# A change to a kernel

A Trainium2 kernel in raw Bass. Each change is traced through the code before it is run; then its result is given, and at the end why.

## The inputs

From the reference program:

~~~python
kernel_name = 'mk_seq_postln_d2_jaxref_r4_19a700'
~~~

The reference program's inputs, by name, type and shape:

~~~text
L0_attn_x: float32 [4, 2048, 256]
L0_attn_Wqkvg: float32 [1024, 256]
L0_attn_bqkvg: float32 [1024]
L0_attn_wave_frequency: float32 [16]
L0_attn_wave_damping: float32 [16]
L0_attn_wave_phase: float32 [16]
L0_attn_field_coupling: float32 [16, 16]
L0_attn_Wout: float32 [256, 256]
L0_attn_bout: float32 [256]
L0_ffn_sim_matrix: float32 [256, 16]
L0_ffn_gates: float32 [16]
L0_ffn_q_proj: float32 [16, 256, 64]
L0_ffn_k_proj: float32 [16, 256, 64]
L0_ffn_v_proj: float32 [16, 256, 64]
L0_ffn_o_proj: float32 [16, 64, 256]
L1_attn_W_in: float32 [256, 1024]
L1_attn_conv_w: float32 [512, 1, 4]
L1_attn_conv_b: float32 [512]
L1_attn_W_x: float32 [512, 32]
L1_attn_W_dt: float32 [512, 512]
L1_attn_b_dt: float32 [512]
L1_attn_A_log: float32 [16]
L1_attn_D: float32 [512]
L1_attn_W_out: float32 [512, 256]
L1_ffn_router_indices: int32 [512, 2]
L1_ffn_routing_weights: float32 [512, 8]
L1_ffn_gate_up_proj: float32 [8, 256, 512]
L1_ffn_gate_up_proj_bias: float32 [8, 512]
L1_ffn_down_proj: float32 [8, 256, 256]
L1_ffn_down_proj_bias: float32 [8, 256]
~~~

## The kernel

This version passes the check below. Parts that the changes do not touch are left out, as marked.

~~~python
import math
from contextlib import ExitStack
import concourse.bass as bass
from concourse import mybir
F32 = mybir.dt.float32
F32R = mybir.dt.float32r
BF16 = mybir.dt.bfloat16
I32 = mybir.dt.int32
ALU = mybir.AluOpType
ACT = mybir.ActivationFunctionType
AX = mybir.AxisListType
P = 128
BATCH, SEQ, D = 4, 2048, 256
TILES = SEQ // P
CHUNK = 512
CHUNKS = SEQ // CHUNK
# ... lines 17 to 19 left out
LAST = FIELD - 2
EXPERTS, EHD = 16, 64
QKV = 3 * EHD
# ... lines 23 to 27 left out
HALF = SEQ // 2
def build_program(nc, t, out):
    kpad = nc.dram_tensor("kernel_rows", (HEADS, 640), F32).ap()
    x2_dram = nc.dram_tensor("x_after_layer0", (BATCH, SEQ, D), F32).ap()
    x2T_dram = nc.dram_tensor("xT_after_layer0", (BATCH, D, SEQ), F32).ap()
    bc_dram = nc.dram_tensor("bc_rows", (2 * STATE, SEQ), F32).ap()
    top = ExitStack()
    with top:
        def tile(stack, name, shape, dt=F32):
            return stack.enter_context(nc.sbuf_tensor(name, shape, dt))
        sems = {}
        def sem(name):
            if name not in sems:
                sems[name] = top.enter_context(nc.semaphore(name))
            return sems[name]
# ... lines 43 to 47 left out
        def bank(i, n=1):
            return PS[:, i * CHUNK:(i + n) * CHUNK]
# ... lines 50 to 121 left out
def layer0(nc, t, out, top, tile, sem, sems, clear, bank, ident, ones, half_pow, layer_norm, kpad, x2_dram,
           x2T_dram):
    with ExitStack() as L:
# ... lines 125 to 127 left out
        wo = [tile(L, "wo_" + part, [P, EXPERTS * EHD // P, D], F32R) for part in ("hi", "lo")]
# ... lines 129 to 137 left out
        xT = tile(L, "xT", [P, KC, SEQ])
        with ExitStack() as s:
# ... lines 140 to 155 left out
            wo_in = tile(s, "wo_in", [P, EXPERTS * EHD // P, D])
# ... lines 157 to 308 left out
def wave_branch(nc, t, b, s, tile, sem, bank, ident, tok, xT, wqkvg, bq, bg_half, bout, wout, toep, cct,
                layer_norm):
    qg = tile(s, "qg", [P, KC, SEQ])
# ... lines 312 to 321 left out
    with nc.Block() as block:
# ... lines 323 to 358 left out
        def _(dve):
# ... lines 360 to 364 left out
            for u, (c, n) in enumerate(units):
                w, at = u % 2, slice(n * CHUNK, (n + 1) * CHUNK)
# ... lines 367 to 371 left out
                dve.scalar_tensor_tensor(qg[:, c, at], tmp[:, w, 4, :], 1.0, qf[:, 0, :], ALU.add, ALU.mult)
# ... lines 373 to 384 left out
                    reverse(c, FIELD // P - 1)
    tr, trc, cv, cvc, fcr = (sem(n) for n in ("dep_tr", "dep_copied", "conv_ready", "conv_copied", "field_ready"))
    wd, mm, su = sem("wave_done"), sem("wout_ready"), sem("wout_used")
    ln1 = layer_norm("ln1", s, tok, xT)
    with nc.Block() as block:
        @block.tensor
        def _(pe):
            for sc in range(4):
                for c in range(KC):
                    last = pe.transpose(bank(sc)[:, c * P:(c + 1) * P], conv[:, c, sc * P:(sc + 1) * P], ident[:, :])
                last.then_inc(tr, 1)
            pe.wait_ge(trc, 4)
            for c in range(KC):
                steps = [(0, 0)] + [(e, sc) for sc in range(1, 4) for e in range(2)] + [(1, 0)]
                for q, (e, sc) in enumerate(steps):
                    for j in range(4):
                        h = c * 8 + 2 * j + e
                        last = pe.matmul(bank(4 + c)[32 * j:32 * j + 32, sc * P:FIELD], dpad[:, sc, h, :],
                                         toep[:, h, 0:FIELD - sc * P], start=(q == 0), stop=(q == len(steps) - 1),
                                         tile_position=(0, 32 * j))
                last.then_inc(cv, 1)
            pe.wait_ge(cvc, KC)
            for m in range(KC):
                for k in range(KC):
                    last = pe.matmul(bank(6 + m), cct[:, k, m * P:(m + 1) * P], conv[:, k, :],
                                     start=(k == 0), stop=(k == KC - 1))
                last.then_inc(fcr, 1)
            for i in range(TILES):
                pe.wait_ge(wd, i // 4 + 1)
                if i >= 6:
                    pe.wait_ge(su, i - 5)
                for k in range(KC):
                    last = pe.matmul(bank(i % 6)[:, 0:D],
                                     qg[:, k, i * P:(i + 1) * P], wout[:, k, :], start=(k == 0), stop=(k == KC - 1))
                last.then_inc(mm, 1)
                if i in (10, 14):
                    ln1.transpose(pe, (i - 10) // 4)
            ln1.transpose(pe, 2)
            ln1.transpose(pe, 3)
        @block.scalar
        def _(act):
            for c in range(KC):
                act.wait_ge(cv, c + 1)
                act.activation(conv[:, c, :], bank(4 + c), ACT.Copy).then_inc(cvc, 1)
            for g in range(TILES // 4):
                ln1.copy(act, g)
        @block.gpsimd
        def _(pool):
            for g in range(TILES // 4):
                ln1.root(pool, g)
        @block.vector
        def _(dve):
            for sc in range(4):
                dve.wait_ge(tr, sc + 1)
                src = bank(sc)[:, 0:D].rearrange("p (j e d) -> p j e d", e=2, d=HD)
                dst = dpad[:, sc, :, :].rearrange("p (j e) c -> p j e c", e=2)
                dve.tensor_copy(dst[:, :, 0, 0:HD], src[:, :, 0, :])
                dve.tensor_copy(dst[:, :, 1, HD:2 * HD], src[:, :, 1, :]).then_inc(trc, 1)
            for m in range(KC):
                dve.wait_ge(fcr, m + 1)
                dve.tensor_copy(lastg[:, m:m + 1], bank(6 + m)[:, LAST:LAST + 1])
                dve.tensor_tensor(qg[:, m, 0:LAST + 1], qg[:, m, 0:LAST + 1], bank(6 + m)[:, 0:LAST + 1], ALU.mult)
            dve.drain()
            for n in range(CHUNKS):
                at = slice(max(LAST + 1, n * CHUNK), (n + 1) * CHUNK)
                for m in range(KC):
                    op = dve.tensor_scalar(qg[:, m, at], qg[:, m, at], lastg[:, m:m + 1], None, ALU.mult)
                op.then_inc(wd, 1)
            for g in range(TILES // 4):
                for i in range(4 * g, 4 * g + 4):
                    dve.wait_ge(mm, i + 1)
                    dve.tensor_tensor(tok[:, i, :], tok[:, i, :], bank(i % 6)[:, 0:D], ALU.add).then_inc(su, 1)
                ln1.statistics(dve, g)
                if g:
                    ln1.scale(dve, g - 1)
            ln1.scale(dve, TILES // 4 - 1)
def head_mixture(nc, t, b, s, tile, sem, bank, ident, half_pow, tok, xT, wmoh, wo, simn, gate_sig, causal, ident_bf,
                 layer_norm, x2_dram, x2T_dram):
    rw = tile(s, "rw", [P, TILES, EXPERTS])
    attn = tile(s, "attn", [P, TILES, EHD])
# ... lines 465 to 471 stand in the diff
        top8 = tile(g, "top8", [P, TILES, 8])
        best = tile(g, "best", [P, TILES])
        ss, rs = tile(g, "ss", [P, TILES]), tile(g, "rs", [P, TILES])
        sq = tile(g, "sq", [P, 2, D])
        sr, sp_, lr, le, lx = (sem(n) for n in ("norm_sums", "norm_root", "logits_mm", "logits", "logits_exp"))
        with nc.Block() as block:
            @block.tensor
            def _(pe):
                for i in range(TILES):
                    for k in range(KC):
                        last = pe.matmul(bank(0, 4)[:, i * P:(i + 1) * P], xT[:, k, i * P:(i + 1) * P],
                                         simn[:, k, :], start=(k == 0), stop=(k == KC - 1))
                last.then_inc(lr, 1)
            @block.scalar
            def _(act):
                for i in range(TILES):
                    if i >= 2:
                        act.wait_ge(sr, i - 1)
                    act.activation(sq[:, i % 2, :], tok[:, i, :], ACT.Square, accum_out=ss[:, i:i + 1])\
                       .then_inc(sr, 1)
                act.wait_ge(le, 1)
                act.activation(ex[:, :, :], lg[:, :, :], ACT.Exp).then_inc(lx, 1)
            @block.gpsimd
            def _(pool):
                pool.wait_ge(sr, TILES)
                pool.tensor_tensor(rs[:, :], ss[:, :], half_pow[:, :], ALU.pow).then_inc(sp_, 1)
            @block.vector
            def _(dve):
                def wide(a):
                    return a.unsqueeze(2).broadcast_to([P, TILES, EXPERTS])
                dve.wait_ge(sp_, 1)
                dve.tensor_scalar(rs[:, :], rs[:, :], 1e-12, None, ALU.max)
                dve.drain()
                dve.reciprocal(rs[:, :], rs[:, :])
                dve.drain()
                dve.wait_ge(lr, 1)
                dve.tensor_tensor(lg[:, :, :], bank(0, 4).rearrange("p (i e) -> p i e", e=P)[:, :, 0:EXPERTS],
                                  wide(rs[:, :]), ALU.mult)
                dve.drain()
                dve.tensor_tensor(lg[:, :, :], lg[:, :, :],
                                  gate_sig[:, :].unsqueeze(1).broadcast_to([P, TILES, EXPERTS]), ALU.subtract)\
                   .then_inc(le, 1)
                dve.drain()
                for i in range(TILES):
                    dve.max(top8[:, i, :], lg[:, i, :])
                dve.drain()
                dve.tensor_copy(best[:, :], top8[:, :, 0])
                dve.drain()
                dve.memset(top8[:, :, 2:8], -3e38)
                dve.drain()
                for i in range(TILES):
                    dve.match_replace(rep[:, i, :], top8[:, i, :], lg[:, i, :], 1e30)
                dve.drain()
                dve.tensor_scalar(fb[:, :, :], rep[:, :, :], 1e29, None, ALU.is_gt)
                dve.tensor_scalar(best[:, :], best[:, :], 0.0, None, ALU.is_le)
                dve.drain()
                dve.tensor_tensor(fb[:, :, :], fb[:, :, :], wide(best[:, :]), ALU.mult)
                dve.wait_ge(lx, 1)
                dve.scalar_tensor_tensor(ex[:, :, :], lg[:, :, :], 0.0, ex[:, :, :], ALU.is_gt, ALU.mult)
                dve.drain()
                dve.tensor_tensor(ex[:, :, :], ex[:, :, :], fb[:, :, :], ALU.add)
                dve.drain()
                dve.tensor_reduce(ss[:, :], ex[:, :, :], AX.X, ALU.add)
                dve.drain()
                dve.reciprocal(ss[:, :], ss[:, :])
                dve.drain()
                dve.tensor_tensor(rw[:, :, :], ex[:, :, :], wide(ss[:, :]), ALU.mult)
    with ExitStack() as g:
        acc = tile(g, "acc", [P, 2, 4, QKV])
        acc2 = tile(g, "acc2", [P, 2, QKV])
        qk = tile(g, "qk", [P, 2, 2, 2, EHD])
        xhi, xlo = (tile(g, n, [P, 2, KC, P], F32R) for n in ("xhi", "xlo"))
        SLABS = EXPERTS * QKV // CHUNK
        pr, pa, pu, au, qr, qt, qc, ql, hi, lo = (sem(n) for n in (
            "slab_ready", "weighed_by_act", "slab_used", "acc_used", "qk_ready", "qk_tr", "qk_hi_ready", "qk_lo_ready",
            "x_hi_ready", "x_lo_ready"))
        def expert_slab(e):
            return ((e + 1) * QKV - 1) // CHUNK
        def expert(e):
            return bank(0, SLABS)[:, e * QKV:(e + 1) * QKV]
        with nc.Block() as block:
# ... lines 553 to 558 stand in the diff
                        pool.wait_ge(pr, SLABS * (i - 1))
                    pool.tensor_tensor(xlo[:, i % 2, :, :], xT[:, :, i * P:(i + 1) * P],
                                       xhi[:, i % 2, :, :].bitcast(F32), ALU.subtract).then_inc(lo, 1)
            @block.tensor
            def _(pe):
                def flip(i):
                    pe.wait_ge(qr, i + 1)
                    if i >= 2:
                        pe.wait_ge(ql, i - 1)
                    for w in range(2):
                        last = pe.transpose(bank(6 + i % 2)[:, w * P:(w + 1) * P],
                                            qk[:, i % 2, w, :, :].rearrange("p r d -> p (r d)"), ident[:, :])
                    last.then_inc(qt, 1)
                passes = [(x, part, k) for x, part in ((xhi, 0), (xhi, 1), (xlo, 0)) for k in range(KC)]
                for i in range(TILES):
                    pe.wait_ge(lo, i + 1)
                    for j in range(SLABS):
                        if i and j < 2:
                            pe.wait_ge(pa, 4 * (i - 1) + 3 + j)
                        if i and j:
                            pe.wait_ge(pu, (SLABS - 1) * (i - 1) + j)
                        for q, (x, part, k) in enumerate(passes):
                            last = pe.matmul(bank(j), x[:, i % 2, k, :],
                                             wmoh[part][:, k, j * CHUNK:(j + 1) * CHUNK],
                                             start=(q == 0), stop=(q == len(passes) - 1))
                        last.then_inc(pr, 1)
                    if i:
                        flip(i - 1)
                flip(TILES - 1)
            @block.vector
            def _(dve):
                def low_parts(i):
                    at = slice(i * P, (i + 1) * P)
# ... lines 592 to 598 stand in the diff
                        if e == 4 or expert_slab(e) > expert_slab(e - 1):
                            dve.wait_ge(pr, SLABS * i + expert_slab(e) + 1)
                        if e == 4:
                            dve.wait_ge(pa, 4 * i + 4)
                        if e % 4 == 0:
                            dve.drain()
                        op = dve.scalar_tensor_tensor(acc[:, i % 2, e % 4, :], expert(e), rw[:, i, e:e + 1],
                                                      acc[:, i % 2, e % 4, :], ALU.mult, ALU.add)
                        done = (e + 1) * QKV // CHUNK - e * QKV // CHUNK
                        if done:
                            op.then_inc(pu, done)
                    dve.drain()
                    dve.tensor_tensor(acc2[:, :, :], acc[:, i % 2, 0:2, :], acc[:, i % 2, 2:4, :], ALU.add).then_inc(au, 1)
                    dve.drain()
                    if i >= 2:
                        dve.wait_ge(qt, i - 1)
                    dve.tensor_tensor(v[:, i, 0:EHD], acc2[:, 0, 2 * EHD:QKV], acc2[:, 1, 2 * EHD:QKV], ALU.add)
                    twice = [acc2[:, j, 0:2 * EHD].rearrange("p (w d) -> p w d", d=EHD).unsqueeze(2)
                             .broadcast_to([P, 2, 2, EHD]) for j in range(2)]
                    dve.tensor_tensor(qk[:, i % 2, :, :, :], twice[0], twice[1], ALU.add).then_inc(qr, 1)
                    if i >= 2:
                        low_parts(i - 2)
                low_parts(TILES - 2)
                low_parts(TILES - 1)
            @block.scalar
            def _(act):
                def round_x(i):
                    if i >= 2:
                        act.wait_ge(pr, SLABS * (i - 1))
                    act.activation(xhi[:, i % 2, :, :], xT[:, :, i * P:(i + 1) * P], ACT.Copy).then_inc(hi, 1)
                def weigh(i):
                    if i >= 2:
                        act.wait_ge(au, i - 1)
                    for e in range(4):
                        if e in (0, 2):
                            act.wait_ge(pr, SLABS * i + expert_slab(e) + 1)
                        act.activation(acc[:, i % 2, e, :], expert(e), ACT.Copy, scale=rw[:, i, e:e + 1]).then_inc(pa, 1)
                def round_qk(i):
                    act.wait_ge(qt, i + 1)
                    act.activation(q_parts[:, i * P:(i + 1) * P], bank(6 + i % 2)[:, 0:P], ACT.Copy)
                    act.activation(k_hi2[:, i * P:(i + 1) * P], bank(6 + i % 2)[:, P:2 * P], ACT.Copy)\
                       .then_inc(qc, 1)
                round_x(0)
                round_x(1)
                for i in range(TILES):
                    weigh(i)
                    if i + 2 < TILES:
                        round_x(i + 2)
                    if i:
                        round_qk(i - 1)
                round_qk(TILES - 1)
    with ExitStack() as g:
        prob = tile(g, "prob", [P, 2, SEQ])
        probT = tile(g, "probT", [P, 2, CHUNK])
        mx, den = tile(g, "mx", [P, TILES, CHUNKS]), tile(g, "den", [P, TILES, CHUNKS])
        mneg, dsum = tile(g, "mneg", [P, TILES]), tile(g, "dsum", [P, TILES])
        scale = 1.0 / math.sqrt(EHD)
        sr, mr, pr, tr, tc, pv, ou = (sem(n) for n in (
            "scores_ready", "max_ready", "probs_ready", "probs_tr", "probs_copied", "pv_done", "attn_used"))
        chunks = [(i, c, min(CHUNK, (i + 1) * P - c * CHUNK)) for i in range(TILES)
                  for c in range(-(-(i + 1) * P // CHUNK))]
        first = {i: min(n for n, x in enumerate(chunks) if x[0] == i) for i in range(TILES)}
        first[TILES] = len(chunks)
        with nc.Block() as block:
            @block.sync
            def _(sp):
                sp.dma_start(xT[:, :, :], t["xT"][(b + 1) % BATCH].rearrange("(k p) n -> p k n", p=P))\
                  .then_inc(sem("next_xT"), 16)
                sp.wait_ge(sem("next_xT"), 16)
            @block.tensor
            def _(pe):
                def scores(i):
                    tile_q = slice(i * P, (i + 1) * P)
                    for n in range(first[i], first[i + 1]):
                        _, c, keys = chunks[n]
                        if i and c < first[i] - first[i - 1]:
                            pe.wait_ge(pr, first[i - 1] + c + 1)
# ... lines 676 to 682 stand in the diff
                                             stop=True)
                        last.then_inc(sr, 1)
                def values(n):
                    i, c, keys = chunks[n]
                    pe.wait_ge(tc, n + 1)
                    if c == 0 and i >= 2:
                        pe.wait_ge(ou, i - 1)
                    for j in range(keys // P):
                        a = c * (CHUNK // P) + j
                        last = pe.matmul(bank(6 + i % 2)[:, 0:P], probT[:, n % 2, j * P:(j + 1) * P],
                                         v[:, a, :], start=(a == 0), stop=(a == i))
                    last.then_inc(pv, 1)
                scores(0)
                for i in range(TILES):
                    if i + 1 < TILES:
                        scores(i + 1)
                    for n in range(first[i], first[i + 1]):
                        _, c, keys = chunks[n]
                        pe.wait_ge(pr, n + 1)
                        if n >= 2:
                            pe.wait_ge(tc, n - 1)
                        for j in range(keys // P):
                            a = c * CHUNK + j * P
                            last = pe.transpose(bank(4 + n % 2)[:, j * P:(j + 1) * P], prob[:, i % 2, a:a + P],
                                                ident[:, :])
                        last.then_inc(tr, 1)
                        if n:
                            values(n - 1)
                values(len(chunks) - 1)
            @block.vector
            def _(dve):
                def maximum(i):
                    for n in range(first[i], first[i + 1]):
                        _, c, keys = chunks[n]
                        dve.wait_ge(sr, n + 1)
                        dve.reduce_max(mx[:, i, c:c + 1], bank(c)[:, 0:keys], axis=AX.X)
                    dve.drain()
                    top = mx[:, i, 0:1]
                    if first[i + 1] - first[i] > 1:
                        top = mneg[:, i:i + 1]
                        dve.reduce_max(top, mx[:, i, 0:first[i + 1] - first[i]], axis=AX.X)
                        dve.drain()
                    dve.tensor_scalar(mneg[:, i:i + 1], top, -scale, None, ALU.mult).then_inc(mr, 1)
                def result(i):
                    dve.wait_ge(pr, first[i + 1])
                    dve.reduce_sum(dsum[:, i:i + 1], den[:, i, 0:first[i + 1] - first[i]], axis=AX.X)
                    dve.drain()
                    dve.reciprocal(dsum[:, i:i + 1], dsum[:, i:i + 1])
                    dve.drain()
                    dve.wait_ge(pv, first[i + 1])
                    dve.tensor_scalar(attn[:, i, :], bank(6 + i % 2)[:, 0:EHD], dsum[:, i:i + 1], None, ALU.mult)\
                       .then_inc(ou, 1)
                maximum(0)
                for i in range(TILES):
                    if i + 1 < TILES:
                        maximum(i + 1)
                    for n in range(first[i], first[i + 1]):
                        keys = chunks[n][2]
                        dve.wait_ge(tr, n + 1)
                        if n >= 2:
                            dve.wait_ge(pv, n - 1)
                        dve.tensor_copy(probT[:, n % 2, 0:keys], bank(4 + n % 2)[:, 0:keys]).then_inc(tc, 1)
                        if i and n == first[i]:
                            result(i - 1)
                result(TILES - 1)
            @block.scalar
            def _(act):
                for i in range(TILES):
                    act.wait_ge(mr, i + 1)
                    for n in range(first[i], first[i + 1]):
                        _, c, keys = chunks[n]
                        act.activation(prob[:, i % 2, c * CHUNK:c * CHUNK + keys], bank(c)[:, 0:keys], ACT.Exp,
                                       bias=mneg[:, i:i + 1], scale=scale, accum_out=den[:, i, c:c + 1])\
                           .then_inc(pr, 1)
    heads.close()
    with ExitStack() as g:
        x2T = tile(g, "x2T_out", [P, KC, SEQ])
        mix = tile(g, "mix", [P, 2, EXPERTS, EHD])
        mix_hi, mix_lo = (tile(g, n, [P, 2, 8, P], F32R) for n in ("mix_hi", "mix_lo"))
        mr, tr, th, tc, yr, yu, st = (sem(n) for n in (
# ... lines 763 to 765 left out
        with nc.Block() as block:
# ... lines 767 to 778 left out
            def _(pool):
                for i in range(TILES):
                    if i >= 2:
                        pool.wait_ge(tr, 2 * i - 2)
                    pool.tensor_tensor(mix[:, i % 2, :, :],
                                       attn[:, i, :].unsqueeze(1).broadcast_to([P, EXPERTS, EHD]),
                                       rw[:, i, :].unsqueeze(2).broadcast_to([P, EXPERTS, EHD]), ALU.mult)\
# ... lines 786 to 856 left out
def layer1(nc, t, out, top, tile, sem, sems, clear, bank, ident, ones, layer_norm, x2_dram, x2T_dram, bc_dram):
    with ExitStack() as L:
        kept = tile(L, "kept", [P, MOE_TOK // P, D])
        with ExitStack() as W:
# ... lines 861 to 868 left out
            bc3 = tile(W, "bc3", [P, SEQ], BF16)
            tok = tile(W, "tok1", [P, TILES, D])
            xT = tile(W, "x2T", [P, KC, SEQ])
# ... lines 872 to 914 left out
def state_space(nc, b, s, tile, sem, bank, ident, tok, xT, w_in, w_dt, w_x, w_out, cw, cb, bdt, dskip, a_neg, pick, bc3,
                x2_dram, x2T_dram, bc_dram, kept, layer_norm, out):
    LATE = TILES // 2
    u = tile(s, "u", [P, KI, SEQ])
    dt = tile(s, "dt", [P, KI, SEQ])
    dtu = tile(s, "dtu", [P, KI, SEQ])
    with ExitStack() as g:
# ... lines 922 to 933 left out
        rest = dtu[0:2 * STATE, KI - 1, HALF:SEQ]
        bc_bank, dt_bank = [4, 6], [6, 4, 6, 4, 0, 2, 4, 6]
        with nc.Block() as block:
# ... lines 937 to 1040 left out
            def _(dve):
# ... lines 1042 to 1055 left out
                def split_bc(half):
                    at = slice(half * HALF, (half + 1) * HALF)
                    dve.wait_ge(bcc, half + 1)
                    dve.tensor_copy(bc3[0:32, at], bc[:, :])
                    dve.drain()
                    dve.tensor_tensor(rest, bc[:, :], bc3[0:32, at], ALU.subtract)
# ... lines 1062 to 1064 left out
                    dve.tensor_copy(bc3[32:64, at], mid[:, :])
                    dve.tensor_tensor(bc3[64:96, at], rest, mid[:, :], ALU.subtract).then_inc(bs, 1)
# ... lines 1067 to 1071 left out
                def softplus(v):
                    half, m = units[v]
                    at = slice(half * HALF, (half + 1) * HALF)
                    dve.wait_ge(ln, 2 * v + 2)
                    dve.scalar_tensor_tensor(dt[:, m, at], bank(dt_bank[v], 2), bdt[:, m:m + 1], dtu[:, m, at],
                                             ALU.add, ALU.max).then_inc(du, 1)
                    dve.drain()
                    dve.tensor_tensor(dtu[:, m, at], dt[:, m, at], u[:, m, at], ALU.mult)
# ... lines 1080 to 1102 left out
    with ExitStack() as g:
# ... lines 1104 to 1113 left out
        last = len(units) - 1
# ... lines 1115 to 1130 left out
        with nc.Block() as block:
            @block.tensor
            def _(pe):
                def spread(row, half, at, ready):
                    for j in range(2):
                        op = pe.matmul(bank(at + j), pick[:, row, :],
# ... lines 1137 to 1162 left out
            def _(sp):
# ... lines 1164 to 1168 left out
                for v, (r, n) in enumerate(units):
                    at = where(r)[2]
# ... lines 1171 to 1177 left out
                    sp.dma_start(c_sb[:, v % 3, :], bc_dram[N + n, at].partition_broadcast(P)).then_inc(cl[v % 3], 16)
            @block.scalar
            def _(act):
                def decay(v):
                    r, n = units[v]
                    m, _, at = where(r)
# ... lines 1184 to 1187 left out
                    act.activation(decay_at(v), dt[:, m, at], ACT.Exp, scale=a_neg[:, n:n + 1]).then_inc(dr, 1)
# ... lines 1189 to 1201 left out
            def _(pool):
                def times_u(v):
                    p = on_pool.index(v)
                    m, _, at = where(units[v][0])
                    pool.wait_ge(bl[p % 2], 16 * (p // 2 + 1))
                    pool.tensor_tensor(bu_at[p % 2], bu_at[p % 2], dtu[:, m, at], ALU.mult).then_inc(bp, 1)
# ... lines 1208 to 1216 left out
            def _(dve):
                def times_u(v):
                    r, n = units[v]
                    m, _, at = where(r)
                    dve.wait_ge(br, spread_upto(v))
                    dve.tensor_tensor(b_bank(v), dtu[:, m, at], b_bank(v), ALU.mult).then_inc(bd, 1)
# ... lines 1223 to 1239 left out
                def collect_y(r):
                    m, _, at = where(r)
                    dve.wait_ge(yr, N * (r + 1))
                    dve.scalar_tensor_tensor(dt[:, m, at], u[:, m, at], dskip[:, m:m + 1], bank(Y, 2), ALU.mult,
# ... lines 1244 to 1252 left out
    with ExitStack() as g:
# ... lines 1254 to 1260 left out
        with nc.Block() as block:
# ... lines 1262 to 1305 left out
            def _(dve):
                def gate(u):
                    n, h = units[u]
                    at = slice(n * CHUNK, (n + 1) * CHUNK)
# ... lines 1310 to 1314 left out
                    dve.tensor_tensor(dt[:, 2 * h:2 * h + 2, at], dt[:, 2 * h:2 * h + 2, at], th[:, u % 2, :, :],
# ... lines 1316 to 1345 left out
            def _(sp):
# ... lines 1347 to 1349 left out
                for n in range(CHUNKS):
                    at = slice(n * CHUNK, (n + 1) * CHUNK)
                    sp.wait_ge(pr, 2 * n + 2)
                    sp.dma_start(xT[:, :, at],
                                 x2T_dram[(b + BATCH - 1) % BATCH].rearrange("(k p) n -> p k n", p=P)[:, :, at])\
# ... lines 1355 to 1370 left out
    two = tile(s, "two", [1, P])
# ... lines 1372 to 1486 left out
def _layout(x):
# ... lines 1488 to 1492 left out
    return {
# ... lines 1494 to 1506 left out
        "Wo": g("L0_ffn_o_proj").reshape(EXPERTS * EHD, D),
# ... lines 1508 to 1523 left out
def kernel(**inputs):
# ... lines 1525 to 1533 left out
    out = nc.dram_tensor("out", (BATCH, SEQ, D), F32, kind="ExternalOutput").ap()
# ... lines 1535 to 1537 left out
~~~

## The check

Each version is built for the chip and then run in the instruction-level simulator with its race detector on. The run must end, and the outputs must be finite and agree with the reference within bounds. A version can fail by a data race, a semaphore race, a deadlock, NaN or inf, wrong values, a read of memory that it has not written, or a refusal by the build. The simulator fills memory that was never written with NaN and refuses most reads of bytes that still belong to an earlier tile. The race detector takes semaphore waits and drains, with what follows from them, as order. Queue order serves between TensorE's matmuls and transposes, except in the row-tile case below; on another engine it does not order a compute instruction's write after an earlier compute instruction's read, whatever the distance. It also counts as data races, when nothing orders them, two engines on one PSUM bank and 32-partition quadrant, reads included; two matmuls from different row tiles of one tiling mode into one bank and quadrant; and two Pool instructions in which different Q7 cores both read or both write the same 16 partitions, the cores being counted from each operand's start partition. A wait on an engine's compute instruction covers its earlier compute instructions. Most reads of SBUF or PSUM bytes last written under another tensor's name are refused, padding included.

## Change 1, to the kernel above

~~~diff
--- before.py
+++ after.py
@@ -465,7 +465,7 @@
     heads = s.enter_context(ExitStack())
     q_parts = tile(heads, "q_parts", [P, SEQ], F32R)
     k_hi2 = tile(heads, "k_hi2", [P, SEQ], F32R)
-    k_lo = tile(heads, "k_lo", [EHD, SEQ], F32R)
+    k_lo = tile(heads, "k_lo", [P, SEQ], F32R)
     v = tile(heads, "v", [P, TILES, P])
     with ExitStack() as g:
         lg, ex, fb, rep = (tile(g, n, [P, TILES, EXPERTS]) for n in ("lg", "ex", "fb", "rep"))
@@ -553,6 +553,7 @@
             @block.gpsimd
             def _(pool):
                 pool.memset(v[:, :, EHD:P], 0.0)
+                pool.memset(k_lo[EHD:P, :].bitcast(F32), 0.0)
                 for i in range(TILES):
                     pool.wait_ge(hi, i + 1)
                     if i >= 2:
@@ -592,7 +593,7 @@
                     dve.wait_ge(qc, i + 1)
                     dve.tensor_tensor(q_parts[EHD:P, at], bank(6 + i % 2)[EHD:P, 0:P], q_parts[EHD:P, at].bitcast(F32),
                                       ALU.subtract)
-                    dve.tensor_tensor(k_lo[:, at], bank(6 + i % 2)[0:EHD, P:2 * P], k_hi2[0:EHD, at].bitcast(F32),
+                    dve.tensor_tensor(k_lo[0:EHD, at], bank(6 + i % 2)[0:EHD, P:2 * P], k_hi2[0:EHD, at].bitcast(F32),
                                       ALU.subtract).then_inc(ql, 1)
                 for i in range(TILES):
                     for e in range(4, EXPERTS):
@@ -676,7 +677,7 @@
                         at = slice(c * CHUNK, c * CHUNK + keys)
                         pe.matmul(bank(c)[:, 0:keys], q_parts[:, tile_q], k_hi2[:, at], start=True, stop=False)
                         diagonal = n == first[i + 1] - 1
-                        last = pe.matmul(bank(c)[:, 0:keys], q_parts[0:EHD, tile_q], k_lo[:, at], start=False,
+                        last = pe.matmul(bank(c)[:, 0:keys], q_parts[:, tile_q], k_lo[:, at], start=False,
                                          stop=not diagonal)
                         if diagonal:
                             last = pe.matmul(bank(c)[:, keys - P:keys], ident_bf[:, :], causal[:, :], start=False,
~~~

### Trace

1. The hunks, in order.
- Hunk 1: `k_lo` grows from `[EHD, SEQ]` (64 partitions) to `[P, SEQ]`, still `F32R`.
- Hunk 2: a new Pool `memset` of `k_lo[EHD:P, :].bitcast(F32)`, partitions 64 to 127, 2048 columns, no semaphore.
- Hunk 3: the DVE write in `low_parts` names `k_lo[0:EHD, at]`; `ql` unchanged.
- Hunk 4: the second scores matmul into `bank(c)` takes `q_parts[:, tile_q]` and `k_lo[:, at]`, so K goes from 64 to 128.

2. Space. The row is 2048 × 4 = 8192 bytes per partition before and after, and the allocator reserves a tile's bytes on all 128 partitions whatever its partition count. Nothing grows and no address moves.

3. Memset legality. Is the operand allowed on Pool? It is in SBUF, starts at partition 64, spans 64 partitions and has a 4-byte dtype. The destination is written as `F32` while the matmul reads it as `F32R`. The other producers in this block, `xhi`, `xlo`, `q_parts`, `k_hi2` and `k_lo[0:EHD]`, write through the `F32R` view and use `.bitcast(F32)` only for reads, so this write is of a new kind. Whether the build demands that the producer of a float32r matmul operand write that dtype, the Trainium skill does not say. The value is 0.0, all-zero bits, so no rounding question arises for the data. The question stays open as a build risk that the printed lines neither show nor exclude.

4. Pool neighbours. The check flags two Pool instructions in which different cores both write the same 16 partitions, cores counted from each operand's start partition. Before the new line stands `pool.memset(v[:, :, EHD:P], 0.0)`: start partition 0, so partitions 64 to 79 fall to core 4. The new memset starts at 64, so partitions 64 to 79 fall to core 0, 80 to 95 to core 1 against core 5, 96 to 111 to core 2 against 6, 112 to 127 to core 3 against 7. Both instructions write, and no wait or drain stands between them: the first carries no `then_inc`. The rule speaks of partitions, not bytes, so the tensors being `v` and `k_lo` does not lift it. The condition is met.

5. The following neighbour. Trip i = 0 runs `pool.wait_ge(hi, 1)`, then `pool.tensor_tensor(xlo[:, 0, :, :], ...)`, writing 128 partitions from start 0, partitions 64 to 127 by cores 4 to 7. `hi` comes from `round_x(0)` on ScalarE, which waits on nothing from Pool. So the new memset is not ordered before this write either. The Trainium skill, GPSIMD Engine Reference, warns that consecutive Pool instructions are no barrier between cores: a core starts the next instruction once its own share ends. Trip i = 1 waits `hi >= 2`, also free of Pool. Trip i = 2 adds `pr >= 6`; that follows `pe.wait_ge(lo, 1)`, which covers the earlier memsets, and so does trip 15 with `pr >= 84`. Two further unordered pairs exist, at i = 0 and 1. Before the change every printed Pool write in this block began at partition 0, so the cores matched.

6. Earlier owners of the bytes. Partitions 64 to 127 of `k_lo` are first touched by a write, at the head of a new block; the earlier block's tiles `lg`, `ex` lie in a later allocation. The memset reads nothing, so no stale read occurs.

7. Hunk 3. `k_lo[0:EHD, at]` equals the old `k_lo[:, at]`: 64 partitions × 128 columns, `at` = 0:128 for i = 0 and 1920:2048 for i = 15. It is disjoint from the memset's partitions. Same instruction as before.

8. Hunk 4. The reader sits in the next block. All 128 partitions are written under the name `k_lo`: 0 to 63 by `low_parts(0..15)`, 64 to 127 by the memset, which `lo` covers through PE. For i = 0, keys = 128; for i = 15, four chunks of 512. `q_parts[64:128]` holds finite low parts, multiplied by zeros, so the sum equals the old q_hi · k_lo. Both matmuls are now full-row, with `start=True` then `start=False`. Values and PSUM flags hold.

9. Weighing. Space, values and coverage close. The build question of step 3 rests on unknown behaviour. The Pool conflict of steps 4 and 5 follows from printed lines and is present on every schedule: the `k_lo` memset from partition 64 against the `v` memset from partition 0, with nothing between. The forecast is a data race there. A pass would need the detector to apply the rule only to shared bytes.

Verdict before the run: it fails with a data race (chance of passing: 30 in 100).

### Result

The version failed with a data race.

~~~text
RaceCondition: Serialization hazard (Pool instruction with Q7 core 4 writing SBUF partitions 64-79 then Pool instruction with Q7 core 0 writing SBUF partitions 64-79): the earlier instruction is Pool instruction #25 and engine Pool is only synchronized with Pool instructions through #24 when the current instruction issues; two Q7 cores both reading, or both writing, the same 16 SBUF partitions at the same time can corrupt data and hang the Pool engine (seen on trn2 hardware). Make the Pool engine wait for the earlier instruction's completion before it issues the current one.
Earlier instruction:
I-989 :  PL Memset out=[dt.float32@v_set+64:[[2048, 128], [128, 16], [1, 64]]] mode=Const constant=0 
Current instruction:
I-990 :  PL Memset out=[dt.float32@k_lo_set+131072:[[2048, 64], [1, 2048]]] mode=Const constant=0 
~~~

## Trying a fix

Step 4 found it: message instructions I-989 and I-990 are `v`'s memset from partition 0 and `k_lo`'s from 64, so core 4 and core 0 both write partitions 64-79 unordered. Starting the `k_lo` memset at 0 matches cores everywhere, step 5's `xlo` pairs included, without a new semaphore.

~~~diff
--- before.py
+++ after.py
@@ -554,5 +554,5 @@
             def _(pool):
                 pool.memset(v[:, :, EHD:P], 0.0)
-                pool.memset(k_lo[EHD:P, :].bitcast(F32), 0.0)
+                pool.memset(k_lo[:, :].bitcast(F32), 0.0)
                 for i in range(TILES):
                     pool.wait_ge(hi, i + 1)
~~~

Every printed Pool write in this block now starts at partition 0, so each core keeps its own 16 partitions. The new risk is that the memset also covers rows 0 to 63, which DVE writes later. `low_parts` waits on `qc`, which follows `qt`, and PE signals `qt` after waiting on `lo`, which covers the memset; the low parts therefore land last. The space is unchanged. The `F32` write of a matmul operand remains a small doubt. Chance of passing: 90 in 100.

The patched version passed the check.

The pass confirms that one start partition for all printed Pool writes of the block cures the fault, and that the existing chain `lo`, `qt`, `qc` orders the zeroing before the DVE writes; it was not run on a chip. No wait is added and no part of the change is lost. The price is that rows 0 to 63 are zeroed and then overwritten. No other printed place needs mending.

## Why change 1 failed

The deciding rule comes from the check: cores are counted from each operand's start partition, and two different cores must not both write, or both read, the same 16 partitions without order between the instructions. Here both write. In the passing kernel nothing but the common start at partition 0 protected these lines: each core met its own partitions again, so no wait was needed.

The message reports corruption and Pool hangs seen on trn2.

The trace in hindsight. Step 4 decided it, with the pair that the message names. Step 8's order holds as well: TensorE waits for `lo` in the earlier block, that wait covers the Pool memset issued before the `lo` increments, and the scores matmuls follow it on the same engine. The runs settle step 3's doubt for this memset only: the build accepted its `F32` write to an `F32R` tile, and the patched version passed with it. The first run also shows that the rule applies across different tensors. It stopped before step 5's pairs at i = 0 and 1; in the patched version their cores match too.

To carry over. When a change adds a Pool instruction whose operand starts at another partition than those of the Pool instructions around it, count the cores from each operand's start partition for it and for every Pool instruction not ordered against it. A 16-partition group that two different cores both write, or both read, needs a wait or an explicit drain between the instructions, or operands whose start partitions give the group to the same core, even across different tensors.
